# A change to a kernel

A Trainium2 kernel in raw Bass. Each change is traced through the code before it is run; then its result is given, and at the end why.

## The inputs

The reference program's inputs, by name, type and shape:

~~~text
x: float32 [16, 128, 256]
ctx_2048: float32 [16, 128, 256]
mask_BxSx4224_bf0: bool [16, 128, 528]
L0_xattn_wq: float32 [256, 256]
L0_xattn_wk: float32 [256, 256]
L0_xattn_wv: float32 [256, 256]
L0_xattn_wo: float32 [256, 256]
L0_ffn_wa: float32 [256, 16]
L0_ffn_rg: float32 [16, 256, 128]
L0_ffn_rgb: float32 [16, 128]
L0_ffn_rw1: float32 [16, 256, 128]
L0_ffn_rb1: float32 [16, 128]
L0_ffn_rw2: float32 [16, 128, 256]
L0_ffn_rb2: float32 [16, 256]
L0_ffn_sg: float32 [2, 256, 128]
L0_ffn_sgb: float32 [2, 128]
L0_ffn_sw1: float32 [2, 256, 128]
L0_ffn_sb1: float32 [2, 128]
L0_ffn_sw2: float32 [2, 128, 256]
L0_ffn_sb2: float32 [2, 256]
L1_xattn_Wq: float32 [128, 128]
L1_xattn_bq: float32 [128]
L1_xattn_Wk: float32 [32, 128]
L1_xattn_bk: float32 [32]
L1_xattn_Wv: float32 [32, 128]
L1_xattn_bv: float32 [32]
L1_xattn_Wo: float32 [128, 128]
L1_xattn_bo: float32 [128]
L1_ffn_W_up: float32 [1024, 256]
L1_ffn_W_gate: float32 [1024, 256]
L1_ffn_W_down: float32 [256, 1024]
~~~

## The kernel

This version passes the check below. Parts that the changes do not touch are left out, as marked.

~~~python
from contextlib import ExitStack
import numpy as np
import concourse.bass as bass
from concourse import mybir
ALU = mybir.AluOpType
ACT = mybir.ActivationFunctionType
AX = mybir.AxisListType
F32 = mybir.dt.float32
BF16 = mybir.dt.bfloat16
F16 = mybir.dt.float16
U32 = mybir.dt.uint32
I32 = mybir.dt.int32
P = 128
B = 16
D = 256
DB = D // P
GB = 4
NG = B // GB
TOK = GB * P
E = 16
ES = 18
F = 128
DE = 1024
EB = DE // P
H = 16
KV = 4
HD = P // H
T = D
TERMS = 3
ROWS = 48
X_SCALE = 1024.0
SPLIT_TOP = 8192.0
TINY = 1e-12
LN_EPS = 1e-5
QUANT_EPS = 1e-8
THIRDS = 3
ET = ES // THIRDS
CHUNKS = 3 * THIRDS
EW = 6 * D
BLOCKS = 2 * B + E
PAIRS = BLOCKS // 2
SLOTS = BLOCKS * P
SHARED_FIRST = B
UNITS = [("shared", n // 2, n % 2) for n in range(SHARED_FIRST)]
UNITS += [("routed", n, 0) for n in range(PAIRS)]
LAST_ROUTED = SHARED_FIRST + PAIRS - 1
LOADS = [u for u in UNITS if u[0] == "routed" or u[2] == 0]
XT_SLOTS = 6
WS_SLOTS = 4
YO_SLOTS = 3
def load_of(i):
    kind, n, _ = UNITS[i]
    return LOADS.index((kind, n, 0))
SHARED_UNIT = {(n, e): i for i, (kind, n, e) in enumerate(UNITS) if kind == "shared"}
LAST_USER = {load_of(i): i for i in range(len(UNITS))}
ABS_AT = {3: 0, 24: 1, 36: 2}
QUANT_AT = {7: 0, 26: 1, 39: 2}
PAIRS_C = GB // 2
SPG = PAIRS_C * KV
DVE_SPLITS = (0, 1, 3)
# ... lines 61 to 67 stand in the diff
        room = 0 if pauses(s) else STEPS if s > STEPS else min(2, max(0, s - 2 - t))
        at.append(list(range(t, min(t + room, STEPS))))
        t += len(at[-1])
    return at
def front():
    p = [("rows0", 0), ("xt", 0), ("q", 0), ("rows0", 1), ("mags", 0), ("k", 0), ("mags", 1), ("mags", 2), ("s", 0), ("mags", 3)]
    mags = {(0, "v"): (4,), (0, "pt"): (5, 6), (0, "q"): (7, 8)}
    high = {(0, "kv1"): (0,), (1, "pt"): (1,), (1, "k"): (2,), (1, "gates"): (3,), (2, "pt"): (4,), (2, "k"): (5,), (2, "gates"): (6,),
            (3, "pt"): (7,), (3, "route"): (8,)}
    for g in range(NG):
        later = [("xt", g + 1)] if g + 1 < NG else []
        later += [("v", g), ("pt", g)]
        later += [("q", g + 1)] if g + 1 < NG else []
        later += [("rank", g - 2)] if g >= 2 else []
        later += [("xt2", g - 1)] if g else []
        later += [("at", g)]
        later += [("k", g + 1)] if g + 1 < NG else []
        later += [("scales",)] if g == 0 else []
        later += [("route", g - 1)] if g else []
        later += [("o", g)]
        later += [("rows0", g + 2)] if g + 2 < NG else []
        later += [("s", g + 1)] if g + 1 < NG else []
        later += [("rows1", g), ("kv1", g)]
        later += [("gates", g - 1)] if g else []
        for piece in later:
            p += [piece] + [("mags", n) for n in mags.get((g, piece[0]), ())] + [("high", n) for n in high.get((g, piece[0]), ())]
    return p
def experts():
    among = {0: [("route", 3), ("gates", 3)], 2: [("rank", 3), ("turned",), ("total",)], 3: [("starts",)],
             4: [("blocks",)]}
    for g in range(NG):
        among[7 + g] = [("bias2", g)]
    for i, n in ABS_AT.items():
        among.setdefault(i, []).append(("abs", n))
    for i, n in QUANT_AT.items():
        among.setdefault(i, []).append(("quant", n))
    among[0] += [("keys", 0)]
    among[3] += [("allsum", 0)]
    among[8] += [("raw", 1)]
    among[25] = [("allsum", 1)]
    among[27] = [("raw", 2)]
    among[37] = [("allsum", 2)]
    p = [("hidden", 0), ("split", 0), ("hidden", 1), ("split", 1), ("rank", 2), ("xt2", 3)]
    for i in range(len(UNITS)):
        p += [("down", i)]
        if i + 2 < len(UNITS):
            p += [("hidden", i + 2)]
        p += [("evict", i)]
        if i + 2 < len(UNITS):
            p += [("split", i + 2)]
        p += among.get(i, [])
    p += [("gather", 0), ("combine", 0), ("combine", 1), ("rows2", 0), ("gather", 1), ("q1", 0), ("q1", 1), ("q1r", 0), ("q1r", 1),
          ("combine", 2), ("combine", 3), ("rows2", 1), ("q1", 2), ("q1", 3), ("q1r", 2), ("q1r", 3), ("gather", 2), ("gather", 3)]
    return p
def around(s):
    g, o = divmod(s, SPG)
    side = [[], [], [], []]
    if g + 1 < NG:
        t = GB * (g + 1)
        if o == 1:
            for n in range(GB):
                side[n] += [("combine", t + n)]
            side[2] += [("rows2", t // 2)]
        if o == 2:
            side[0] += [("rows2", t // 2 + 1)]
        if o == 3:
            side[0] += [("keys", g + 1)]
            side[1] += [("q1", t)]
            side[2] += [("q1r", t)]
            side[3] += [("q1", t + 1)]
        if o == 4:
            side[0] += [("q1r", t + 1)]
            side[1] += [("q1", t + 2)]
            side[2] += [("q1r", t + 2)]
            side[3] += [("q1", t + 3)]
        if o == 5:
            side[0] += [("q1r", t + 3)]
            side[3] += [("gather", 2 * g + 4), ("gather", 2 * g + 5)] if g + 2 < NG else []
    if g:
        n = 2 * (g - 1)
        if o == 0:
            side[3] += [("inv", n)]
        if o == 1:
            side[3] += [("nd", n)]
        if o == 2 and g < NG:
            side[1] += [("o1", n)]
            side[2] += [("o1s", n)]
        if o == 4:
            side[1] += [("inv", n + 1)]
        if o == 5:
            side[1] += [("nd", n + 1)]
        if o == 6:
            side[1] += [("o1", n + 1)]
            side[2] += [("o1s", n + 1)]
            side[3] += [("rows4", g - 1)]
    if pauses(s):
        if o:
            e = EB * (g - 1)
# ... lines 166 to 172 stand in the diff
            side[1] += [("prod", e + 4), ("ffn", e + 6), ("prod", e + 5)]
            side[2] += [("ffn", e + 7), ("prod", e + 6), ("prod", e + 7)]
            side[3] += [("down4", 2 * g - 4), ("down4", 2 * g - 3), ("down4s", g - 2)]
    return side
def attention():
    p, flushed, last = [], set(), -1
    for s, steps in enumerate(scores()):
        going, side = s < STEPS, around(s)
        tiles = [(t, k) for t in steps for k in range(4)]
        each = len(tiles) // 4
        for n in range(4):
            if n == 1 and s % 2 == 0 and 0 < s <= STEPS:
                p += [("mt", s // 2 - 1)]
            if going:
                p += [("max", KV * s + n)]
            for t, k in tiles[each * n:each * n + each]:
                behind = t > 0 and t - 1 not in flushed
                if behind and k % 2 == 0:
                    p += [("pv", 2 * (t - 1) + k // 2)]
                p += [("st", 4 * t + k)]
                if behind and k == 2:
                    p += [("take", t - 1)]
                last = t
            if pauses(s) and n < 2 and last not in flushed:
                p += [("pv", 2 * last + n)]
                if n:
                    p += [("take", last)]
                    flushed.add(last)
            p += side[n]
# ... lines 202 to 210 stand in the diff
    for n in range(e + EB + 1, e + 2 * EB):
        p += [("ffn", n), ("prod", n - 1)]
    p += [("prod", e + 2 * EB - 1), ("down4", 2 * g), ("down4", 2 * g + 1), ("down4s", g)]
    return p
PIECES = front() + experts() + attention()
BANKS = 8
RINGS = {"main": (0, 1, 2, 3, 4, 5, 6), "max": (0, 1, 2), "st": (3, 4, 5, 6), "pv": (7,)}
def tiles_of(piece):
    what, *n = piece
    n = n[0] if n else 0
    two = [2 * n, 2 * n + 1]
    if what in ("xt", "q", "k", "v", "pt", "at", "xt2"):
        return [(what, m, "main", 1, 1) for m in two]
    if what in ("s", "o"):
        return [(what, m, "main", 1, 2) for m in two]
    if what in ("route", "rank", "turned", "total"):
        return [(what, n, "main", 1, 1)]
    if what == "starts":
        return [(what, n, "main", 1, 2)]
    if what == "blocks":
        return [(what, n, "main", 1, 2)]
    if what == "kv1":
        return [("k1", n, "main", 1, 2), ("v1", n, "main", 1, 1)]
    if what == "hidden":
        parts = 2 if UNITS[n][0] == "routed" else 1
        return [("gate", n, "main", 1, parts), ("up", n, "main", 1, parts)]
    if what == "down":
        return [("down" if UNITS[n][0] == "shared" else "downr", n, "main", 1, 1)]
    if what == "bias2":
        return [("ct", n, "main", 1, 1)] + [("bias2", m, "main", 1, 1) for m in two]
    if what == "q1":
        return [("q1", n, "max", 1, 2)]
    if what == "mt":
        return [("mt", n, "max", 1, 2)]
    if what == "max":
        return [("smax", m, "max", 1, 1) for m in two]
    if what == "st":
        return [("st", n, "st", 2, 1)]
    if what == "pv":
        return [("pv", n // 2, "pv", 1, 1)] if n % 2 == 0 else []
    if what == "o1":
        return [("o1", n, "max", 1, 1)]
    if what == "xt4":
        return [("xt4", m, "st", 1, 1) for m in two]
    if what == "ffn":
        return [("up4", n, "st", 1, 1), ("gate4", n, "st", 1, 1)]
    if what == "down4":
        return [("down4", n, "st", 1, 2)]
    return []
class Ring:
    def __init__(self):
        self.bank, self.full, self.empty, self.parts, self.after, self.counter = {}, {}, {}, {}, {}, {}
        owner, at, filled, emptied = {}, dict.fromkeys(RINGS, 0), {}, {}
        for piece in PIECES:
            for stage, n, ring, size, parts in tiles_of(piece):
                banks = [RINGS[ring][(at[ring] + b) % len(RINGS[ring])] for b in range(size)]
                at[ring] += size
                counter = self.counter[stage] = "tiles" if ring == "main" else stage
                filled[counter] = filled.get(counter, 0) + 1
                emptied[stage] = emptied.get(stage, 0) + parts
                self.bank[stage, n], self.parts[stage, n] = banks[0], parts
                self.full[stage, n], self.empty[stage, n] = filled[counter], emptied[stage]
                self.after[stage, n] = sorted({owner[b] for b in banks if b in owner})
# ... lines 274 to 280 left out
def rope_tables():
    inv = (np.float32(1.0) / np.float32(10000.0) ** (np.arange(0, HD, 2, dtype=np.float32) / np.float32(HD)))
    freq = np.arange(T, dtype=np.float32)[:, None] * inv.astype(np.float32)[None, :]
# ... lines 284 to 288 left out
    return np.ascontiguousarray(np.stack(q + k, axis=1))
def build(nc, a):
    with ExitStack() as ctx:
# ... lines 292 to 336 left out
        cum = sb("cum", [P, NG + 1, E], BF16)
# ... lines 338 to 348 left out
        mhi, mlo = sb("mhi", [32, 4, P], BF16), sb("mlo", [32, 4, P], BF16)
# ... lines 350 to 354 left out
        RW = sb("RW", [P, ES * EW // 2])
# ... lines 356 to 382 left out
        inv = sb("inv", [P, PAIRS_C, 64])
        num, den = (part(RS, 2048 + 1024 * k, 1024).rearrange("p (b k) -> p b k", b=GB) for k in range(2))
        U = [part(r, at, 2048).rearrange("p (h i k) -> p h i k", i=2, h=KV) for r, at in ((RS, 4096), (wqkvo, 0))]
        hlo = part(RS, 6144, 2048, F16).rearrange("p (e k) -> p e k", e=EB)
# ... lines 387 to 392 left out
        QS = [part(r, at, 4096, BF16).rearrange("p (b h k) -> p b h k", b=PAIRS_C, h=H) for r, at in ((xrow, 0), (RW, 4096))]
# ... lines 394 to 396 left out
        hhi = part(RW, 10240, 2048, F16).rearrange("p (e k) -> p e k", e=EB)
# ... lines 398 to 402 left out
        kd = nc.dram_tensor("k_scratch", [NG, TERMS, GB, HD, KV, T], BF16, kind="Internal").ap()
# ... lines 404 to 406 left out
        emptied = {st: sem(f"emptied_{st}") for st in RING.stages}
        x_in, ctx_in, ctxT_in = sems("x_in", NG), sems("ctx_in", 2), sems("ctxT_in", 2)
# ... lines 409 to 420 left out
        k_stored, xd_stored = sems("k_stored", NG), sems("xd_stored", NG)
# ... lines 422 to 432 left out
        m_stacked = sems("m_stacked", 4)
# ... lines 434 to 444 left out
        def empty(stage, n, done=None):
            return emptied[stage], RING.empty[stage, n] - (0 if done is None else RING.parts[stage, n] - done)
        def norm(n, g, count=1):
            return (n // 2 * NG + g) * count
# ... lines 449 to 451 left out
        def split_queries(eng, n):
            g, j = divmod(n, GB)
# ... lines 454 to 469 left out
        def _(sp):
# ... lines 471 to 479 left out
            def load_chunk(c):
                third, m = divmod(c, 3)
# ... lines 482 to 526 left out
            def at(g):
                if g + 2 < NG:
# ... lines 529 to 542 left out
            def kv1(g):
                if g == NG - 1:
# ... lines 545 to 547 left out
                if g + 2 < NG:
# ... lines 549 to 560 left out
            def evict(i):
# ... lines 562 to 566 left out
            def keys(g):
                sp.wait_ge(k_stored[g], 16)
                if g >= 2:
                    sp.wait_ge(*full("st", 4 * (SPG * (g - 1) - 1) + 3))
# ... lines 571 to 574 left out
                for i in range(2):
                    for r, term in enumerate((0, 0, 0, 1, 1, 2)):
                        sp.dma_start(KS[g % 2][64 * i + 8 * r:64 * i + 8 * r + 8, :, :, :].rearrange("d b h k -> d b (h k)"),
                                     kd[g, term].rearrange("(b i) d h k -> i d b (h k)", i=2)[i]).then_inc(k_stacked, 16)
            def q1(n):
                g, j = divmod(n, GB)
                i, p = j % 2, j // 2
                sp.wait_ge(q_split[i], n // 2 + 1)
                if g >= 2:
                    sp.wait_ge(*full("st", 4 * (SPG * (g - 1) - 1) + 3))
                if g:
                    sp.wait_ge(*full("smax", 64 * (g - 1) + 32 * p))
                if n == 0:
                    for k in range(NG):
                        sp.wait_ge(xd_stored[k], 16)
                if g == 0:
                    for r, term in enumerate((0, 1, 2, 0, 1, 0)):
                        at = 64 * i + HD * r
                        sp.dma_start(QS[0][at:at + HD, p, :, :].rearrange("r h k -> r (h k)"), qsplit[:, j, term, :])\
# ... lines 594 to 599 left out
            def stacked_queries(n):
                g, j = divmod(n, GB)
# ... lines 602 to 604 left out
                for r0, count in ((0, 3), (3, 2), (5, 1)):
                    at = 64 * i + HD * r0
                    sp.dma_start(QS[g % 2][at:at + HD * count, p, :, :].rearrange("r h k -> r (h k)"), flat[0:HD * count])\
                        .then_inc(q_stacked[j], 16)
            def take(t):
                if t % KV != KV - 1:
                    return
                g, p = divmod(t // KV, PAIRS_C)
                sp.wait_ge(*empty("pv", t))
                for q in range(KV):
                    sp.dma_start(inv[32 * q:32 * q + 32, p, :], U[p][32 * q + HD:32 * q + HD + 1, :, :, :].rearrange("r h i k -> r (h i k)"))\
                        .then_inc(sums_in[p], 16)
                if g:
                    sp.wait_ge(*full("o1", 2 * (g - 1) + p))
# ... lines 619 to 621 left out
            def inverses(n):
                g, p = divmod(n, PAIRS_C)
                sp.wait_ge(den_inv, n + 1)
                sp.dma_start(ud[n].rearrange("q h i (c k) -> (q h i c) k", k=64), inv[:, p, :]).then_inc(inv_stored, 16)
# ... lines 626 to 634 left out
            does = dict(at=at, kv1=kv1, down=down, evict=evict, keys=keys, q1r=q1, take=take, inv=inverses, down4s=down4)
# ... lines 636 to 638 left out
            sp.wait_ge(stored, 16 * NG)
        @block.gpsimd
        def _(pool):
# ... lines 642 to 687 left out
                pool.tensor_copy(terms[:, 1, :], kres).then_inc(k_step, 1)
                pool.wait_ge(k_step, 3 * g + 3)
                pool.tensor_tensor(terms[:, 2, :], kres, terms[:, 1, :], ALU.subtract).then_inc(k_split, 1)
            def scales():
                pool.wait_ge(mags_done, 12)
                pool.partition_all_reduce(mags_all[:], mags6[:], P, bass.bass_isa.ReduceOp.max).then_inc(mags_full, 1)
            def high(n):
                c = CHUNK_ORDER[n]
                third, m = divmod(c, 3)
                for h in range(2):
                    experts = slice(third * ET + 3 * h, third * ET + 3 * h + 3)
                    pool.wait_ge(w_high, 2 * n + h + 1)
                    pool.tensor_tensor(W_parts[:, experts, m, 1, :], scaled[:, h, :, :], W_parts[:, experts, m, 0, :], ALU.subtract)\
                        .then_inc(w_low, 1)
            def keys(g):
                if g:
                    return
                pool.wait_ge(w_low, 2 * CHUNKS)
                pool.memset(KS[0], 1.0).then_inc(pads, 1)
                pool.wait_ge(k_split, NG)
                pool.memset(KS[1], 1.0).then_inc(pads, 1)
                load_raw(0)
            def load_raw(n):
                if n:
                    pool.wait_ge(tern_done, n)
                else:
                    pool.wait_ge(*full("o", B // 2 - 1))
                pool.dma_start(raw, a[("wup", "wgate", "wdown")[n]]).then_inc(raw_in, 16)
            def blocks():
                pool.wait_ge(placed, 1)
                pool.wait_ge(row_lo, NG)
                pool.wait_ge(xs_zeroed, 16)
                for n in range(2 * B):
                    pool.indirect_dma_start(xs, bass.IndirectOffsetOnAxis(pos[:, n:n + 1], 0), rows[:, n // 2, :], None)\
                        .then_inc(scattered, 16)
            def quant(n):
                pool.wait_ge(abs_sums, n + 1)
                pool.partition_all_reduce(wsum[:, n, 1:2], wsum[:, n, 0:1], P, bass.bass_isa.ReduceOp.add).then_inc(abs_total, 1)
            def gather(n):
                if n >= 2:
                    pool.wait_ge(combined, 2 * (2 * n - 2))
                else:
                    for k in range(YO_SLOTS):
                        pool.wait_ge(y_stored[k], 16 * ((PAIRS - 1 - k) // YO_SLOTS + 1))
                for t in (2 * n, 2 * n + 1):
                    for k in range(2):
                        pool.indirect_dma_start(yk[:, t % GB, k, :], None, ys, bass.IndirectOffsetOnAxis(pos[:, 2 * t + k:2 * t + k + 1], 0))\
                            .then_inc(y_back[n % 2], 16)
            def rows2(n):
                pair = slice(2 * n, 2 * n + 2)
                pool.wait_ge(ln_mv[0], NG + n + 1)
                pool.tensor_scalar(var[0][:, pair], mv[0][:, pair, 1], LN_EPS, None, ALU.add).then_inc(ln_var[0], 1)
                pool.wait_ge(ln_var[0], NG + n + 1)
                pool.tensor_tensor(rstd[0][:, pair], var[0][:, pair], minus_half[:, 0:2], ALU.pow).then_inc(ln_rstd[0], 1)
                if n >= 2:
                    pool.wait_ge(ln_rstd[0], NG + n + 1)
                    normalise_pair(pool, n)
            def nd(n):
                g, p = divmod(n, 2)
                pool.wait_ge(nd_in[p], 32 * KV * (g + 1))
                for j in (2 * p, 2 * p + 1):
                    pool.tensor_tensor(num[:, j, :], num[:, j, :], den[:, j, :], ALU.mult).then_inc(normed, 1)
            def q1(n):
# ... lines 751 to 756 stand in the diff
                e = n % EB
                pool.wait_ge(h_hi, n + 1)
                if e == 0 and n:
# ... lines 760 to 766 stand in the diff
                if (what, *n) == ("rows0", 0):
                    masks()
        @block.scalar
        def _(act):
            def xt(g):
                for d in range(DB):
                    act.wait_ge(*full("xt", 2 * g + d))
                    act.activation(xnT[g % 2][:, d, :], tile("xt", 2 * g + d), ACT.Copy).then_inc(emptied["xt"], 1)
            def q(g):
                for e in range(DB):
                    act.wait_ge(*full("q", 2 * g + e))
                    act.activation(qT[g % 2][:, e, :], tile("q", 2 * g + e), ACT.Copy, scale=1.0 / 16.0).then_inc(emptied["q"], 1)
            def s(g):
                for j in range(GB):
                    n = GB * g + j
                    act.wait_ge(neg_max, n // 2 + 1)
                    act.activation(pr[g % 2][:, j, :], tile("s", n // 2)[:, (j % 2) * D:(j % 2 + 1) * D], ACT.Exp,
                                   bias=nmax[:, n:n + 1], accum_out=rsum[:, n:n + 1]).then_inc(emptied["s"], 1)
            def at(g):
                for n in range(2):
                    act.wait_ge(*full("at", 2 * g + n))
                    if g >= 2 and n == 0:
                        act.wait_ge(row_lo, g - 1)
                        act.wait_ge(base_sum, g - 1)
                    act.activation(atT[g % 2][:, 2 * n:2 * n + 2, :, :].rearrange("p a b c -> p (a b c)"), tile("at", 2 * g + n),
                                   ACT.Copy).then_inc(emptied["at"], 1)
            def rows1(g):
                act.wait_ge(ln_done[1], GB * (g + 1))
                act.activation(rows[:, GB * g:GB * g + GB, 0:D], xn1[g % 2], ACT.Copy, scale=X_SCALE).then_inc(row_hi, 1)
            def xt2(g):
                for d in range(DB):
                    act.wait_ge(*full("xt2", 2 * g + d))
                    act.activation(xnT2[:, d, :], tile("xt2", 2 * g + d), ACT.Copy).then_inc(emptied["xt2"], 1)
            def route(g):
                act.wait_ge(*full("route", g))
                if g:
                    act.wait_ge(gate_step, GATE_STEPS * (g - 1) + 1)
                act.activation(el[:], tile("route", g)[:, 0:GB * E].rearrange("p (b e) -> p b e", b=GB), ACT.Exp, scale=-1.0)\
                    .then_inc(emptied["route"], 1)
            def high(n):
                c = CHUNK_ORDER[n]
                third, m = divmod(c, 3)
                act.wait_ge(scale_step, SCALE_STEPS)
                for h in range(2):
                    experts = slice(third * ET + 3 * h, third * ET + 3 * h + 3)
                    if n:
                        act.wait_ge(w_low, 2 * n + h - 1)
                    act.activation(scaled[:, h, :, :], W_raw[:, experts, m, :], ACT.Copy, scale=sc[:, 4, m:m + 1]).then_inc(w_scaled, 1)
                    act.wait_ge(w_scaled, 2 * n + h + 1)
                    act.activation(W_parts[:, experts, m, 0, :], scaled[:, h, :, :], ACT.Copy).then_inc(w_high, 1)
            def hidden(i):
                kind, n, e = UNITS[i]
                act.wait_ge(*full("gate", i))
                if i >= 2:
                    act.wait_ge(*empty("up", i - 2))
                else:
                    act.wait_ge(scale_step, SCALE_STEPS)
                for b in range(RING.parts["gate", i]):
                    at = slice(0, 2 * P) if kind == "shared" else slice(b * P, (b + 1) * P)
                    if kind == "routed" and n == 0:
                        act.wait_ge(*empty("blocks", 0))
                    bias = gb[:, E + e:E + e + 1] if kind == "shared" else bias_of[:, 2 * n + b:2 * n + b + 1]
                    act.activation(g_sb[:, i % 2, at], tile("gate", i)[:, at], ACT.Gelu, bias=bias, scale=fac[:, 2:3])\
                        .then_inc(emptied["gate"], 1)
            def split(i):
                act.wait_ge(*empty("up", i))
                if i >= 2:
                    act.wait_ge(*full("down" if UNITS[i - 2][0] == "shared" else "downr", i - 2))
                act.activation(yhi[:, i % 2, :], y_sb[:, i % 2, :], ACT.Copy, scale=fac[:, 4:5]).then_inc(y_hi, 1)
            def evict(i):
                kind, n, _ = UNITS[i]
                if kind == "routed":
                    act.wait_ge(*full("downr", i))
                    if n >= YO_SLOTS:
                        act.wait_ge(y_stored[n % YO_SLOTS], 16 * (n // YO_SLOTS))
                    act.activation(yo[:, n % YO_SLOTS, :, :].rearrange("p b k -> p (b k)"), tile("downr", i), ACT.Copy,
                                   scale=fac[:, 6:7]).then_inc(emptied["downr"], 1)
            def bias2(g):
                act.wait_ge(*full("ct", g))
                if g:
                    act.wait_ge(*full("bias2", 2 * g - 1))
                act.activation(combT, tile("ct", g)[0:ES, :], ACT.Copy).then_inc(emptied["ct"], 1)
            def magnitudes(n):
                act.wait_ge(raw_in, 16 * (n + 1))
                act.activation(tern[n][:], raw, ACT.Abs, accum_out=wsum[:, n, 0:1]).then_inc(abs_sums, 1)
            def st(n):
                act.wait_ge(*full("st", n))
                t, k = divmod(n, 4)
                if t:
                    act.wait_ge(weighted, 2 * (t - 1) + k // 2 + 1)
                act.activation(PT[:, k, :, :].rearrange("p i k -> p (i k)"), tile("st", n, 2), ACT.Exp, scale=float(HD) ** -0.5)\
                    .then_inc(emptied["st"], 1)
            def take(t):
                act.wait_ge(weighted, 2 * t + 2)
                g, p = divmod(t // KV, PAIRS_C)
                if t % KV == 0:
                    if g:
                        act.wait_ge(nd_in[p], 32 * KV * g)
                        act.wait_ge(sums_in[p], 16 * KV * g)
                    elif p:
# ... lines 867 to 880 stand in the diff
                    act.activation(xhi[:, d, :], tile("xt4", 2 * g + d), ACT.Copy).then_inc(x_hi, 1)
            def ffn(n):
                e = n % EB
                act.wait_ge(*full("up4", n))
                if n == 0:
                    act.wait_ge(ffn_consts, 7)
                if n >= 2:
                    act.wait_ge(*empty("gate4", n - 2))
                act.activation(s_sb[:, e % 2, :], tile("up4", n), ACT.Silu, scale=ffn_c[:, 0:1]).then_inc(emptied["up4"], 1)
                if e:
                    hidden_hi(n - 1)
                if e == EB - 1:
                    hidden_hi(n)
            def hidden_hi(n):
                e = n % EB
                act.wait_ge(*empty("gate4", n))
                if e == 0 and n:
# ... lines 898 to 904 stand in the diff
        @block.tensor
        def _(pe):
            def done(i, stage):
                i.then_inc(filled[RING.counter[stage]], 1)
            def mm(out, lhsT, rhs, first=True, last=True):
                return pe.matmul(out, lhsT, rhs, start=first, stop=last)
            def room(stage, n):
                for before in RING.after[stage, n]:
                    pe.wait_ge(*empty(*before))
            def transposes(stage, g, ln, x):
                for d in range(DB):
                    room(stage, 2 * g + d)
                    for j in range(GB):
                        if d == 0:
                            pe.wait_ge(ln_done[ln % 2], norm(ln, g, GB) + j + 1)
                        i = pe.transpose(tile(stage, 2 * g + d)[:, j * P:(j + 1) * P], x[:, j, d * P:(d + 1) * P], ident[:])
                    done(i, stage)
            def xt(g):
                if g == 0:
                    pe.wait_ge(consts, 1)
                transposes("xt", g, 0, xn0[g % 2])
            def project(stage, g, w):
                for e in range(DB):
                    room(stage, 2 * g + e)
                    for d in range(DB):
                        i = mm(tile(stage, 2 * g + e), w[:, d, e * P:(e + 1) * P], xnT[g % 2][:, d, :], d == 0, d == DB - 1)
                    done(i, stage)
            def q(g):
                if g == 0:
                    pe.wait_ge(w_attn0, 32)
                pe.wait_ge(*empty("xt", 2 * g + 1))
                project("q", g, wq0)
            def k(g):
                project("k", g, wk0)
            def s(g):
                pe.wait_ge(*empty("q", 2 * g + 1))
                pe.wait_ge(*empty("k", 2 * g + 1))
                pe.wait_ge(ctxT_in[g % 2], 16 * DB * (g // 2 + 1))
                for n in range(2):
                    room("s", 2 * g + n)
                    for j in (2 * n, 2 * n + 1):
                        for e in range(DB):
                            i = mm(tile("s", 2 * g + n)[:, (j % 2) * D:(j % 2 + 1) * D], qT[g % 2][:, e, j * P:(j + 1) * P],
                                   kcat[g % 2][:, e, j, :, :].rearrange("p a b -> p (a b)"), e == 0, e == DB - 1)
                    done(i, "s")
            def v(g):
                if g == 0:
                    pe.wait_ge(w_attn0v, 32)
                for n in range(2):
                    room("v", 2 * g + n)
                    for j in (2 * n, 2 * n + 1):
                        for d in range(DB):
                            i = mm(tile("v", 2 * g + n)[:, (j % 2) * D:(j % 2 + 1) * D], xnT[g % 2][:, d, j * P:(j + 1) * P],
                                   wv0[:, d, :], d == 0, d == DB - 1)
                    done(i, "v")
            def pt(g):
                for n in range(2):
                    room("pt", 2 * g + n)
                    for j in (2 * n, 2 * n + 1):
                        pe.wait_ge(*empty("s", 2 * g + n, j % 2 + 1))
                        for kb in range(2):
                            i = pe.transpose(tile("pt", 2 * g + n)[:, (j % 2) * D + kb * P:(j % 2) * D + (kb + 1) * P],
                                             pr[g % 2][:, j, kb * P:(kb + 1) * P], ident[:])
                    done(i, "pt")
            def at(g):
                pe.wait_ge(ctx_in[g % 2], 16 * (g // 2 + 1))
                pe.wait_ge(*empty("v", 2 * g + 1))
                for n in range(2):
                    room("at", 2 * g + n)
                    pe.wait_ge(*empty("pt", 2 * g + n))
                    for j in (2 * n, 2 * n + 1):
                        for d in range(DB):
                            for kb, w in enumerate((ctx_sb[g % 2], v_sb[g % 2])):
# ... lines 978 to 989 left out
            def kv1(g):
# ... lines 991 to 993 left out
                for r, w in enumerate((wk1, wk1r)):
# ... lines 995 to 1027 left out
            def turned():
                room("turned", 0)
                pe.wait_ge(scale_step, SCALE_STEPS)
                for n, x in enumerate((gb, ubs)):
                    i = pe.transpose(tile("turned", 0)[0:ES, n * P:(n + 1) * P], x[:], ident[:])
                done(i, "turned")
            def totals():
                room("total", 0)
                done(mm(tile("total", 0)[0:E, 0:1], cum[:, NG, :], ones[:, 0:1]), "total")
# ... lines 1037 to 1049 left out
            def hidden(i):
# ... lines 1051 to 1058 left out
                for m, stage in enumerate(("gate", "up")):
                    room(stage, i)
                    for b, w in enumerate(weights(i)):
                        out = tile(stage, i)[:, b * size:(b + 1) * size]
                        for k, (low, rest) in enumerate(((0, 0), (1, 0), (0, 1))):
                            for d in range(DB):
                                at = (2 * m + low) * D + d * F
                                last = mm(out, w[:, at:at + F], XT[slot][:, 2 * rest + d, b * size:(b + 1) * size],
# ... lines 1067 to 1073 left out
            def down(i):
# ... lines 1075 to 1077 left out
                for b in range(2):
                    w = weights(i)[b % len(weights(i))]
                    for k, (y, low) in enumerate(((yhi, 0), (yhi, 1), (ylo, 0))):
# ... lines 1081 to 1083 left out
            def bias2(g):
# ... lines 1085 to 1091 left out
                for n in range(2):
                    room("bias2", 2 * g + n)
                    if n == 0:
                        pe.wait_ge(*empty("ct", g))
                    for j in range(2):
                        i = mm(tile("bias2", 2 * g + n)[:, j * D:(j + 1) * D], combT[:, (2 * n + j) * P:(2 * n + j + 1) * P], b2[:])
                    done(i, "bias2")
            def q1(n):
                g, j = divmod(n, GB)
                room("q1", n)
# ... lines 1102 to 1104 left out
                for r, w in enumerate((wq1, wq1r)):
                    i = mm(tile("q1", n)[:, r * T:(r + 1) * T], w[:], xn3[:, j, :])
                done(i, "q1")
            def maxima(n):
                t, hh = divmod(n, KV)
                g, r = divmod(t, SPG)
                p, kv = divmod(r, KV)
# ... lines 1112 to 1118 left out
                for qb in range(2):
                    for i in range(2):
                        rows48 = slice(64 * i, 64 * i + ROWS)
                        last = mm(tile("smax", 2 * n + i)[:, qb * T:(qb + 1) * T],
                                  QS[g % 2][rows48, p, KV * kv + hh, qb * P:(qb + 1) * P], KS[g % 2][rows48, p, kv, :])
                        if qb:
                            done(last, "smax")
            def mt(n):
                room("mt", n)
                pe.wait_ge(*empty("smax", 16 * n + 15))
                done(pe.transpose(tile("mt", n)[0:32, 0:P], M[:, n % 4, :], ident[:]), "mt")
            def st(n):
                t, k = divmod(n, 4)
                g, r = divmod(t, SPG)
                p, kv = divmod(r, KV)
                kb, hf = divmod(k, 2)
                if k == 0 and kv % 2 == 0:
                    pe.wait_ge(m_stacked[2 * p + kv // 2], 64 * (g + 1))
                room("st", n)
                for i in range(2):
                    rows50 = slice(64 * i, 64 * i + ROWS + 2)
                    last = mm(tile("st", n, 2)[:, i * 512:(i + 1) * 512], KS[g % 2][rows50, p, kv, kb * P:(kb + 1) * P],
                              QS[g % 2][rows50, p, KV * kv + 2 * hf:KV * kv + 2 * hf + 2, :].rearrange("r h k -> r (h k)"))
                done(last, "st")
            def pv(n):
                t, kb = divmod(n, 2)
                g, r = divmod(t, SPG)
                p, kv = divmod(r, KV)
                if kb == 0:
                    room("pv", t)
                if t == 0 and kb == 0:
                    pe.wait_ge(*empty("v1", NG - 1))
                pe.wait_ge(*empty("st", 4 * t + 2 * kb + 1))
                for i in range(2):
                    at = ((2 * (GB * g + 2 * p + i) + kb) * KV + kv) * (HD + 1)
                    for hh in range(KV):
                        last = mm(tile("pv", t)[32 * hh:32 * hh + 32, i * T:(i + 1) * T], Vs[:, at:at + 32],
# ... lines 1156 to 1158 left out
            def o1(n):
                room("o1", n)
                for i in range(2):
                    pe.wait_ge(normed, 2 * n + i + 1)
                    last = mm(tile("o1", n)[:, i * T:(i + 1) * T], wo1[:], num[:, 2 * (n % 2) + i, :])
                done(last, "o1")
            def xt4(g):
                transposes("xt4", g, 3, xn4)
            def ffn(n):
                g, e = divmod(n, EB)
                for k, stage in enumerate(("up4", "gate4")):
                    room(stage, n)
                    if e == 0 and k == 0:
                        pe.wait_ge(*empty("xt4", 2 * g + 1))
                        if n == 0:
                            pe.wait_ge(ffn_consts, 7)
                    for m, x in enumerate((xhi, xlo)):
# ... lines 1176 to 1179 left out
            def down4(m):
                g, n = divmod(m, 2)
                room("down4", m)
                for j in (2 * n, 2 * n + 1):
                    k = 0
                    for h, ready in ((hhi, h_hi), (hlo, h_lo)):
                        for e in range(EB):
                            if n == 0 and j == 0:
                                pe.wait_ge(ready, EB * g + e + 1)
                            i = mm(tile("down4", m)[:, (j % 2) * D:(j % 2 + 1) * D], h[:, e, j * P:(j + 1) * P],
                                   tern[2][:, e * D:(e + 1) * D], k == 0, k == 2 * EB - 1)
                            k += 1
                done(i, "down4")
            does = dict(xt=xt, q=q, k=k, s=s, v=v, pt=pt, at=at, o=o, kv1=kv1, xt2=xt2, route=route, rank=rank, turned=turned,
                        total=totals, starts=starts, blocks=blocks, hidden=hidden, down=down, bias2=bias2, q1=q1, max=maxima,
                        mt=mt, st=st, pv=pv, o1=o1, xt4=xt4, ffn=ffn, down4=down4)
# ... lines 1196 to 1199 left out
        def _(dve):
# ... lines 1201 to 1219 left out
            def rows0(g):
                if g == 0:
                    statistics0(0)
                if g + 1 < NG:
# ... lines 1224 to 1265 left out
            def mags_of(c, first):
                third, m = divmod(c, 3)
                if first:
                    dve.wait_ge(zeroed, 2)
                    dve.wait_ge(w_small, 16 * 11)
                    for n, bias in enumerate((gb, ub)):
# ... lines 1272 to 1276 left out
            def magnitudes(n):
# ... lines 1278 to 1367 left out
            def turned():
                dve.wait_ge(*full("turned", 0))
                dve.wait_ge(base_sum, NG)
# ... lines 1371 to 1378 left out
            def starts():
                dve.wait_ge(*full("starts", 0))
                dve.wait_ge(emptied["rank"], NG)
# ... lines 1382 to 1413 left out
            def copy_weights(n):
                if n % 2 == 0:
                    if n == 0:
                        dve.wait_ge(*empty("blocks", 0, 1))
                        dve.wait_ge(w_low, 2 * CHUNKS)
                        dve.wait_ge(*full("route", NG - 1))
                    _, rows_of[n] = nc.values_load_multi_w_load_instructions(
                        row_of[0:1, 2 * n:2 * n + 4], engines=[mybir.EngineType.DVE], min_val=0, max_val=(E - 1) * EW,
                        skip_runtime_bounds_check_because="a row of owner has one 1 or none: the value is a multiple of EW up to E - 1")
# ... lines 1423 to 1433 left out
            def evict(i):
# ... lines 1435 to 1447 left out
            def bias2(g):
                for n in (2 * g, 2 * g + 1):
                    dve.wait_ge(*full("bias2", n))
# ... lines 1451 to 1453 left out
                    dve.tensor_tensor(at, at, tile("bias2", n), ALU.add).then_inc(emptied["bias2"], 1)
                    last_sum[n] = empty("bias2", n)
# ... lines 1456 to 1482 left out
            def combine(t):
                g, j = divmod(t, GB)
# ... lines 1485 to 1493 left out
                if t % 2:
                    for m in (t - 1, t):
                        dve.wait_ge(ln_stats[0], NG * GB + m + 1)
                        last = dve.bn_aggr(mv[0][:, m, :], stats[0][:, m, :])
                    last.then_inc(ln_mv[0], 1)
            def rows2(n):
                if n < 2:
                    dve.wait_ge(ln_rstd[0], NG + n + 1)
                    dve.wait_ge(ln_mv[0], NG + n + 1)
                    normalise_pair(dve, n)
            def q1(n):
                g, j = divmod(n, GB)
                dve.wait_ge(*full("q1", n))
                if n >= 2:
                    dve.wait_ge(q_step[n % 2], 4 * (n // 2) - 3)
                for r in range(2):
                    dve.scalar_tensor_tensor(out=qr[:, r, j % 2, :], in0=tile("q1", n)[:, r * T:(r + 1) * T], scalar=bq1[:, r:r + 1],
                                             in1=rope[:, r, :], op0=ALU.add, op1=ALU.mult).then_inc(emptied["q1"], 1)
                if n in DVE_SPLITS:
                    dve.wait_ge(*empty("q1", n))
                    split_queries(dve, n)
            def maxima(n):
                t, hh = divmod(n, KV)
                r = t % SPG
                p, kv = divmod(r, KV)
# ... lines 1519 to 1523 left out
            def mt(n):
                g, r = divmod(n, 4)
                dve.wait_ge(*full("mt", n))
                if g:
                    dve.wait_ge(m_stacked[r], 64 * g)
                t = tile("mt", n)[0:32, 0:P]
                dve.tensor_scalar(mhi[:, r, :], t, -1.0, None, ALU.mult).then_inc(emptied["mt"], 1)
                dve.wait_ge(*empty("mt", n, 1))
                dve.scalar_tensor_tensor(out=mlo[:, r, :], in0=t, scalar=-1.0, in1=mhi[:, r, :], op0=ALU.mult, op1=ALU.subtract)\
                    .then_inc(emptied["mt"], 1)
            def inverses(n):
                g, p = divmod(n, PAIRS_C)
                dve.wait_ge(sums_in[p], 16 * KV * (g + 1))
                dve.reciprocal(inv[:, p, :], inv[:, p, :]).then_inc(den_inv, 1)
            def o1(n):
                g, p = divmod(n, 2)
                t = GB * g + 2 * p
                dve.wait_ge(*full("o1", n))
                at = acc[:, t:t + 2, :].rearrange("p b k -> p (b k)")
                dve.scalar_tensor_tensor(out=at, in0=tile("o1", n), scalar=bo1[:, 0:1], in1=at, op0=ALU.add, op1=ALU.add)\
                    .then_inc(emptied["o1"], 1)
                dve.wait_ge(*empty("o1", n))
# ... lines 1546 to 1549 left out
            def rows4(g):
                normalise(3, g, xn4)
            def xt4(g):
                for d in range(DB):
                    dve.wait_ge(x_hi, 2 * g + d + 1)
                    dve.tensor_tensor(xlo[:, d, :], tile("xt4", 2 * g + d), xhi[:, d, :], ALU.subtract).then_inc(emptied["xt4"], 1)
            def ffn(n):
                e = n % EB
# ... lines 1558 to 1571 left out
            does = dict(rows0=rows0, k=k, s=s, v=v, pt=pt, o=o, rows1=rows1, mags=magnitudes, scales=scales, kv1=kv1, gates=gates,
                        rank=rank, turned=turned, total=totals, starts=starts, blocks=blocks, hidden=hidden, split=split, evict=evict,
                        bias2=bias2, quant=quant, combine=combine, rows2=rows2, q1r=q1, max=maxima, mt=mt, inv=inverses, o1s=o1, rows4=rows4,
                        xt4=xt4, prod=ffn, down4s=down4)
# ... lines 1576 to 1578 left out
def layouts(i):
# ... lines 1580 to 1586 left out
    pv = np.arange(P).reshape(KV, KV, HD).transpose(2, 1, 0).reshape(-1)
# ... lines 1588 to 1590 left out
    return {
# ... lines 1592 to 1600 left out
        "bq1": f(np.stack([bq[by_d], bq[turned]], axis=1)),
        "bk1": f(np.tile(np.stack([bk[k_by_d], bk[k_turned]], axis=1), (GB, 1))),
        "bv1": f(i["L1_xattn_bv"][None]), "wo1": f(Wo.T[pv]), "bo1": f(i["L1_xattn_bo"][:, None]),
        "wup": halves(i["L1_ffn_W_up"]), "wgate": halves(i["L1_ffn_W_gate"]),
        "wdown": f(i["L1_ffn_W_down"].T.reshape(EB, P, D).transpose(1, 0, 2).reshape(P, EB * D)),
# ... lines 1606 to 1617 left out
~~~

## The check

Each version is built for the chip and then run in the instruction-level simulator with its race detector on. The run must end, and the outputs must be finite and agree with the reference within bounds. A version can fail by a data race, a semaphore race, a deadlock, NaN or inf, wrong values, a read of memory that it has not written, or a refusal by the build. The simulator fills memory that was never written with NaN and refuses most reads of bytes that still belong to an earlier tile.

## Change 1, to the kernel above

~~~diff
--- before.py
+++ after.py
@@ -61,7 +61,7 @@
 STEPS = NG * SPG
 def pauses(s):
     g, o = divmod(s, SPG)
-    return o == SPG - 1 and 1 <= g <= NG - 2 or o == 0 and 2 <= g <= NG - 1
+    return o == SPG - 1 and 1 <= g <= NG - 1 or o == 0 and 2 <= g <= NG - 1
 def scores():
     at, t = [], 0
     for s in range(STEPS + 2):
@@ -166,7 +166,7 @@
             side[0] += [("xt4", g - 1)]
             side[1] += [("ffn", e)]
             side[2] += [("ffn", e + 1), ("prod", e), ("ffn", e + 2)]
-            side[3] += [("prod", e + 1), ("ffn", e + 3), ("prod", e + 2)]
+            side[3] += [("prod", e + 1), ("ffn", e + 3), ("prod", e + 2)] + [("prod", e + 3)] * (g == NG - 1)
         else:
             e = EB * (g - 2)
             side[0] += [("ffn", e + 4), ("prod", e + 3), ("ffn", e + 5)]
@@ -202,9 +202,9 @@
             if n == 2 and s % 2 == 0 and 0 < s <= STEPS:
                 p += [("stack", s // 2 - 1)]
     g, e = NG - 1, EB * (NG - 2)
-    p += [("pv", 2 * STEPS - 2), ("pv", 2 * STEPS - 1), ("take", STEPS - 1), ("xt4", g - 1), ("ffn", e), ("ffn", e + 1), ("prod", e),
-          ("ffn", e + 2), ("prod", e + 1), ("o1", 2 * g), ("o1s", 2 * g), ("inv", 2 * g + 1)]
-    for n in range(e + 3, e + EB):
+    p += [("pv", 2 * STEPS - 2), ("pv", 2 * STEPS - 1), ("take", STEPS - 1), ("ffn", e + 4),
+          ("ffn", e + 5), ("prod", e + 4), ("o1", 2 * g), ("o1s", 2 * g), ("inv", 2 * g + 1)]
+    for n in range(e + 6, e + EB):
         p += [("ffn", n), ("prod", n - 1)]
     p += [("prod", e + EB - 1), ("nd", 2 * g + 1), ("down4", 2 * g - 2), ("o1", 2 * g + 1), ("down4", 2 * g - 1), ("o1s", 2 * g + 1),
           ("rows4", g), ("down4s", g - 1), ("xt4", g), ("ffn", e + EB)]
@@ -751,6 +751,14 @@
                 if n not in DVE_SPLITS:
                     pool.wait_ge(*empty("q1", n))
                     split_queries(pool, n)
+            def stack(n):
+                g, r = divmod(n, 4)
+                for i in range(2):
+                    for k, rest in enumerate((mhi, mlo)):
+                        pool.wait_ge(*empty("mt", n, k + 1))
+                        row = 64 * i + ROWS + k
+                        pool.dma_start(QS[g % 2][row:row + 1, r // 2, 8 * (r % 2):8 * (r % 2) + 8, :].rearrange("r h k -> r (h k)"),
+                                      rest[16 * i:16 * i + 16, r, :]).then_inc(m_stacked[r], 16)
             def rows4(g):
                 normalise(3, g)
             def ffn(n):
@@ -760,7 +768,7 @@
                     pool.wait_ge(*full("down4", 2 * (n // EB) - 1))
                 pool.tensor_tensor(hlo[:, e, :], h_sb[:, e % 2, :], hhi[:, e, :], ALU.subtract).then_inc(h_lo, 1)
             does = dict(rows0=rows0, rows1=rows1, kv1=kv1, scales=scales, high=high, keys=keys, blocks=blocks, raw=load_raw, allsum=quant, gather=gather,
-                        rows2=rows2, nd=nd, q1r=q1, rows4=rows4, ffn=ffn)
+                        rows2=rows2, nd=nd, q1r=q1, stack=stack, rows4=rows4, ffn=ffn)
             for what, *n in PIECES:
                 if what in does:
                     does[what](*n)
@@ -867,14 +875,6 @@
                         act.wait_ge(tern_done, 3)
                 act.activation(U[p][:, t % KV, :, :], tile("pv", t).rearrange("p (i k) -> p i k", i=2), ACT.Copy)\
                     .then_inc(emptied["pv"], 1)
-            def stack(n):
-                g, r = divmod(n, 4)
-                for i in range(2):
-                    for k, rest in enumerate((mhi, mlo)):
-                        act.wait_ge(*empty("mt", n, k + 1))
-                        row = 64 * i + ROWS + k
-                        act.dma_start(QS[g % 2][row:row + 1, r // 2, 8 * (r % 2):8 * (r % 2) + 8, :].rearrange("r h k -> r (h k)"),
-                                      rest[16 * i:16 * i + 16, r, :]).then_inc(m_stacked[r], 16)
             def xt4(g):
                 for d in range(DB):
                     act.wait_ge(*full("xt4", 2 * g + d))
@@ -898,7 +898,7 @@
                     act.wait_ge(*full("down4", 2 * (n // EB) - 1))
                 act.activation(hhi[:, e, :], h_sb[:, e % 2, :], ACT.Copy).then_inc(h_hi, 1)
             does = dict(xt=xt, q=q, s=s, at=at, rows1=rows1, xt2=xt2, route=route, high=high, hidden=hidden, split=split,
-                        evict=evict, bias2=bias2, abs=magnitudes, st=st, take=take, stack=stack, xt4=xt4, ffn=ffn)
+                        evict=evict, bias2=bias2, abs=magnitudes, st=st, take=take, xt4=xt4, ffn=ffn)
             for what, *n in PIECES:
                 if what in does:
                     does[what](*n)
~~~

### Trace

1. Hunks in order.
 - `pauses(s)`: the upper bound goes from `NG - 2` to `NG - 1`, so s = 31 (g = 3, o = 7) pauses. This alters `scores()`, the st/pv/take order and ring order.
 - `around`, side[3]: an extra `("prod", e + 3)` when g = 3.
 - Tail of `attention`: `xt4`, four `ffn` and their prods leave; `ffn` 20 and 21 and `prod` 20 open it, and the loop starts at e + 6.
 - Pool gains `stack(n)`: waits on `emptied["mt"]`, DMAs from `mhi`/`mlo` into `QS` rows 48, 49, 112, 113, increments on `m_stacked[r]`.
 - Pool's `does` gains `stack`.
 - Scalar loses `stack`, with its two waits per i, and its `does` entry.

2. Schedule with STEPS = 32, SPG = 8. At first s = 3 gives step [0], s = 14 gives [11]. s = 15 and 16 pause; s = 17 gives [12, 13], s = 18 gives [14, 15]. s = 23 and 24 pause; 25 and 26 catch up to t = 24. s = 30 gives [27], so t = 28. s = 31 is now empty. At s = 32, `min(2, 32 - 2 - 28)` = 2 gives [28, 29]; s = 33 gives [30, 31]. All 32 steps are emitted once.

3. Flush at s = 31: last = 27, so `pv` 54 and 55 and `take` 27 are emitted, and 27 enters `flushed`. At s = 32, tiles of 28 find 27 flushed and emit no second pv. Tiles of 29 emit pv 56, 57 and take 28. s = 33 emits pv and take for 29 and 30; the tail emits 62, 63 and take 31. No piece is doubled or lost.

4. FFN pieces. With e = EB * (3 - 1) = 16, s = 31 emits `xt4` 2, ffn 16, 17, prod 16, ffn 18, prod 17, ffn 19, prod 18, prod 19. The tail emits ffn 20, 21, prod 20, then ffn 22, prod 21, ffn 23, prod 22, and prod 23. Each of 16 to 23 appears once, in order. `rows4` 2 stands at s = 30 (o = 6), ahead of `xt4` 2. The count closes.

5. Is the new DMA legal? `QS` holds 4096 fp32 columns as bf16: 2 x 16 x 256. The destination is 1 x 8 x 256 = 2048 elements, the source 16 partitions x 128 = 2048, both bf16 in SBUF. A plain copy issued from the GpSimd queue is allowed by the Trainium skill's DMA page. Closed.

6. Does the move lose a write-after-read order on `QS`? Scalar had waited for earlier `full("st", ...)` in its own stream. Pool waits `empty("mt", n, k + 1)`, which DVE raises after `full("mt", n)`. Take n = 8, emitted at s = 18, overwriting rows of `QS[0]` last read by st of t = 0 to 7, issued by s = 10. PE issues mt(8) after them, and the Trainium skill's TensorE page states that matmuls complete in program order. The chain st, mt, DVE, Pool holds.

7. First occupation of rows 48 and 49 of `QS[0]` in `xrow`: SP waits `xd_stored[k]` before its `QS[0]` loads. Those feed `maxima`, then mt(0), then stack(0). The wait inside `maxima` stands in left-out lines; whatever it is, the move does not alter it.

8. `mhi`/`mlo` reuse and the semaphore. Each stack gives 4 x 16 = 64. DVE's mt waits `m_stacked[r]` at 64 * g before rewriting, so two groups of increments on one r never overlap. PE waits 64 * (g + 1), the full sum. No different increments can satisfy it. Closed.

9. Pool's new neighbours need an order check, since `stack` now waits behind Pool's own pieces. Pool's `ffn(n)` has `pool.wait_ge(h_hi, n + 1)`. Who raises `h_hi` to n + 1? Scalar's `hidden_hi(n)`, one increment per call. Scalar's `ffn(n)` has `if e: hidden_hi(n - 1)` and, only for e = 7, `hidden_hi(n)`. So `hidden_hi(n)` for e < 7 runs inside Scalar's next piece, `ffn(n + 1)`. Pool at `ffn(n)` stands until Scalar reaches `ffn(n + 1)`.

10. Does that bite at the earlier pauses? At s = 15 the last is ffn 3, so Pool waits for `h_hi` >= 4. ffn 4 is in side[0] of s = 16, which has no st tiles. stack 7 comes at n = 2 of s = 16, after ffn 4 and 5, and at that point Pool may be at ffn 5, waiting for ffn 6 in side[1], also ahead of stack 7. After stack 7 come ffn 7 in the order of side[2] and the rest. Is stack 7 placed after side[2]? It is: `p += side[n]` precedes the `n == 2` line. ffn 7 has e = 7, so Scalar supplies `hidden_hi(7)` itself. No later st is needed for any of this, since s = 16 scores nothing. The same holds at s = 23 and 24 with ffn 8 to 15. Closed.

11. At s = 31 the last is ffn 19, e = 3. Scalar's `ffn(19)` runs `hidden_hi(18)`, leaving `h_hi` at 19. Pool's `ffn(19)` waits for 20. `hidden_hi(19)` is in Scalar's `ffn(20)`, which the diff puts in the tail, after take 31.

12. What stands between on Scalar? st 112 to 127 (t = 28 to 31), takes 28 to 31, then ffn 20. And on Pool behind ffn 19: `("stack", 15)` at s = 32, n = 2, then nd 6. PE's st(120): t = 30, g = 3, r = 6, p = 1, kv = 2, so it waits `m_stacked[3]` >= 256. Stacks 3, 7 and 11 give 192; the last 64 come only from stack(15), since 15 = 4 * 3 + 3.

13. Could st 112 be held as well? t = 28 has r = 4, needing `m_stacked[2]` from stack 14 at s = 30, ahead of ffn 16 in Pool's order; it is served. So st 112 to 119 run. Then the cycle: Pool `ffn(19)` waits for Scalar `ffn(20)`; Scalar, in order, waits at `full("st", 120)`; PE st(120) waits for stack(15); stack(15) is behind Pool `ffn(19)`. With the old code stack(15) was on Scalar's own stream, with no FFN wait of Pool's before it.

14. Is there another way out? `h_hi` has no other producer in the printed lines, and Pool executes its pieces in `PIECES` order. mt(15) on PE and DVE completes, but only Pool issues the DMA. The cycle does not depend on timing.

15. Weighing: the moved DMA is legal, its memory order is carried by mt, and its counts agree. The one fault is the four-party cycle of steps 11 to 13, certain on every schedule, at s = 32 to 33. The forecast is that the run never ends: Pool at `h_hi` >= 20, PE at `m_stacked[3]` >= 256, Scalar at st 120.

Verdict before the run: it deadlocks (chance of passing: 3 in 100).

### Result

The version deadlocked.

~~~text
DeadlockException: Deadlock detected!
simulate(): machine quiescent with 6 timeline(s) still parked — deadlock:
  Core 0: PE waits for PL, PL waits for ACT, ACT waits for PE.
  Core 0: PE is stuck at I-6785 (EventSemaphore, just before kernel.py:910): m_stacked3 (Sem242) is 192 and must be >= 256. PL I-1349 (DMACopy, kernel.py:760) would add 16, but comes 1 instruction after I-1347, where PL is stuck; 3 more instructions would add to it.
  Core 0: PL is stuck at I-1347 (TensorTensor, kernel.py:769): h_hi (Sem252) is 19 and must be >= 20. ACT I-2513 (Activation, kernel.py:899) would add 1, but comes 22 instructions after I-2480, where ACT is stuck; 12 more instructions would add to it.
  Core 0: ACT is stuck at I-2480 (EventSemaphore, just before kernel.py:865): filled_st (Sem107) is 120 and must be >= 121. PE I-6787 (Matmult, kernel.py:910) would add 1, but comes 2 instructions after I-6785, where PE is stuck; 7 more instructions would add to it.
  Core 0: DVE is stuck at I-9505 (EventSemaphore, just before kernel.py:1563): filled_gate4 (Sem101) is 20 and must be >= 21. PE I-6865 (Matmult, kernel.py:910) would add 1, but comes 66 instructions after I-6785, where PE is stuck; 11 more instructions would add to it.
  Core 0: SP is stuck at I-579 (DMACopy, kernel.py:615): emptied_pv (Sem138) is 29 and must be >= 32. ACT I-2489 (Activation, kernel.py:876) would add 1, but comes 6 instructions after I-2480, where ACT is stuck; 2 more instructions would add to it.
~~~

## Trying a fix

Steps 11 to 13 found it: Pool's I-1347 is `ffn(19)` with `h_hi` 19 of 20, holding `stack(15)`, so `m_stacked3` stays 192 of 256; Scalar stands at `filled_st` 121 before `ffn(20)`. Scalar must raise `h_hi` to 20 inside `ffn(19)`, once.

~~~diff
--- before.py
+++ after.py
@@ -888,7 +888,8 @@
                     act.wait_ge(*empty("gate4", n - 2))
                 act.activation(s_sb[:, e % 2, :], tile("up4", n), ACT.Silu, scale=ffn_c[:, 0:1]).then_inc(emptied["up4"], 1)
-                if e:
+                held = EB * (NG - 2) + EB // 2 - 1
+                if e and n - 1 != held:
                     hidden_hi(n - 1)
-                if e == EB - 1:
+                if e == EB - 1 or n == held:
                     hidden_hi(n)
             def hidden_hi(n):
~~~

With `held` = 19, Scalar's `ffn(19)` runs `hidden_hi(18)` and `hidden_hi(19)`, and `ffn(20)` skips the latter, so each `h_hi` count stays single. The new wait needs `prod` 19, which stands at s = 31; the message shows DVE already past it, at `filled_gate4` 21. Pool then reaches `stack(15)`. The remaining risk is a fault hidden in the tail or a race that the detector reports for the moved DMA. Chance of passing: 85 in 100.

The patched version passed the check.

The run bears out the cause: with `h_hi` raised once per n and the 20th inside `ffn(19)`, the check passes; the patched version was not run on a chip. The patch cures the fault. It gives up an overlap: Scalar waits for `prod` 19 ahead of st 112. "Scalar must raise" is too strong: placing `ffn(20)` between `stack(15)` and st(120) in `PIECES`, or Pool's `ffn(19)` behind `stack(15)`, would also break this cycle (neither was run).

## Why change 1 failed

The rule that decides: an engine runs its pieces in `PIECES` order, so a wait ahead of a DMA in its queue must be met by work that does not itself need that DMA. Here the producer lags by one piece, by `if e: hidden_hi(n - 1)`. In the first kernel `stack` was issued by Scalar and ffn 16 to 19 stood in the tail, so the same late call of `hidden_hi` held back no `stack`.

A chip would hang too (not run): no other printed line raises these semaphores, and the Trainium skill names unsatisfiable waits as a cause of hangs and the GpSimd queue as strict FIFO.

The trace in hindsight. The forecast was right, and steps 11 to 13 decided it.

Step 10 is false at "After stack 7 come ffn 7": side[2], with ffn 7, is added before the `n == 2` line, so ffn 7 precedes stack 7, as its next sentences find. With it falls "at that point Pool may be at ffn 5"; Pool must be past ffn 7. Its close stands, since s = 16 scores nothing.

Step 15 is false at "four-party cycle": three engines form it, PE, Pool and Scalar.

Step 7 rests on left-out lines of `maxima`, and says so. The patched version settles the doubts of steps 5 to 8 for the simulator only.

To carry over. When a DMA moves to another engine's queue, check each wait ahead of it there: find the piece that makes the last increment, and whether that piece's engine must first pass work that needs the DMA. A producer that runs one piece late must be checked at every point where the pieces pause.
